# A change to a kernel

A Trainium2 kernel in raw Bass. Each change is traced through the code before it is run; then its result is given, and at the end why.

## The inputs

From the reference program:

~~~python
kernel_name = 'mk_seq_preln_d1_jaxref_r8_221f88'
~~~

The reference program's inputs, by name, type and shape:

~~~text
L0_attn_x: float32 [4, 1024, 128]
L0_attn_dn_g: float32 [128]
L0_attn_dn_b: float32 [128]
L0_attn_gates_w: float32 [128, 384]
L0_attn_gates_b: float32 [384]
L0_attn_lr_w: float32 [128, 1]
L0_attn_lr_b: float32 [1]
L0_attn_out_w: float32 [128, 128]
L0_attn_out_b: float32 [128]
L0_attn_mn_g: float32 [128]
L0_attn_mn_b: float32 [128]
L0_attn_w1: float32 [128, 128]
L0_attn_b1: float32 [128]
L0_attn_w2: float32 [128, 128]
L0_attn_b2: float32 [128]
L0_ffn_gate_w: float32 [8, 128]
L0_ffn_expert_w: float32 [8, 128, 128]
~~~

## The kernel

This version passes the check below. Parts that the changes do not touch are left out, as marked.

~~~python
from contextlib import ExitStack
import concourse.bass as bass
from concourse import mybir
P = 128
Q = 32
EPS = 1e-5
ALU = mybir.AluOpType
ACT = mybir.ActivationFunctionType
AX_X = mybir.AxisListType.X
AX_XY = mybir.AxisListType.XY
F32 = mybir.dt.float32
I32 = mybir.dt.int32
def delta_block_kernel(
    nc: bass.Bass,
    x: bass.AP, dn_g: bass.AP, dn_b: bass.AP, gates_w: bass.AP, gates_b: bass.AP,
    lr_w: bass.AP, lr_b: bass.AP, out_w: bass.AP, out_b: bass.AP,
    mn_g: bass.AP, mn_b: bass.AP, w1: bass.AP, b1: bass.AP, w2: bass.AP, b2: bass.AP,
    gate_w: bass.AP, expert_w: bass.AP,
    out: bass.AP,
):
    NS, L, C = x.shape
    E, F, _ = expert_w.shape
    T = L // P
    NB = P // Q
    TN = T * NS
    NG = 2
    TG = T // NG
    GN = TG * NS
    VW = C + 1
    EH = E // 2
    KW = Q // 2
    assert C == P and F == P and NS == 4 and TN == Q and E == 8 and GN == KW
    PARTS = ((0, 1), (1, 2), (2, 3), (3, 4), (4, 6), (6, 8))
    PART = [j for j, (lo, hi) in enumerate(PARTS) for _ in range(lo, hi)]
    ALL, LOW, HIGH = (0, 1, 2, 3), (0, 1), (2, 3)
    XH_POOL = [(), (0,)] + [LOW] * (TG - 2) + [(0, 1, 2)] * TG
    XH_ACT = [LOW, (2,)] + [(2,)] * (TG - 2) + [()] * TG
    XH_DVE = [HIGH, (1, 3)] + [(3,)] * (T - 2)
    x_v = x.rearrange("n (t p) c -> p t n c", p=P)
    out_v = out.rearrange("n (t p) c -> p t n c", p=P)
    with ExitStack() as ctx:
        def sb(name, shape, dtype=F32):
            return ctx.enter_context(nc.sbuf_tensor(name, shape, dtype))
        def sem(name):
            return ctx.enter_context(nc.semaphore(name))
        ps = ctx.enter_context(nc.psum_tensor("ps", [P, 8, 512], F32))
        def tiles(bank):
            return ps[:, bank, :].rearrange("p (n c) -> p n c", n=NS)
        def rows(t):
            return t.rearrange("p n c -> p (n c)")
        ident = sb("ident", [P, P])
        cent = sb("cent", [P, P])
        epsc, onec = sb("epsc", [P, 1]), sb("onec", [P, 1])
        oner = sb("oner", [1, P])
        pm = sb("pm", [P, 2])
        wall, gall = sb("wall", [P, 3 * C + 1]), sb("gall", [P, 3 * C + 1])
        ball = sb("ball", [1, 3 * C + 1])
        bob = sb("bob", [P, C])
        bmean = sb("bmean", [P, P])
        wvc, wqT = sb("wvc", [P, VW]), sb("wqT", [P, C])
        wo, w1s, w2s, b2s = sb("wo", [P, C]), sb("w1s", [P, C]), sb("w2s", [P, C]), sb("b2s", [P, C])
        cols = sb("cols", [P, 8])
        dng, dnb, bkc, mng, mnb, b1c, dgb, kb = [cols[:, j:j + 1] for j in range(8)]
        vec = [sb(f"vec{j}", [3, P]) for j in range(2)]
        gw = sb("gw", [E, C])
        gwT = sb("gwT", [P, E])
        ew = sb("ew", [P, E, C])
        ewT, ewC = sb("ewT", [P, E, F]), sb("ewC", [P, E * F + E])
        PLACE = (1, 0) + tuple(range(2, E))
        COLS = [slice(0, E + F)] + [slice(E + e * F, E + min(e + 2, E) * F) for e in range(1, E, 2)]
        x_all = sb("x_all", [P, T, NS, C])
        h_all = sb("h_all", [P, T, NS, C])
        xnT_all = sb("xnT_all", [P, T, NS, P])
        kT_all = sb("kT_all", [P, T, NS, P])
        k_all = sb("k_all", [P, T, NS, C])
        v_all = sb("v_all", [P, T, NS, VW])
        gg_all = sb("gg_all", [P, T, NS, P])
        tt_all = sb("tt_all", [P, T, NS, P])
        da_all = sb("da_all", [2 * Q, T, NS, 2 * Q])
        st = sb("st", [P, 3, T, NS, 6])
        mv = sb("mv", [P, 3, T, NS, 2])
        ab, sd = sb("ab", [P, T, 2, NS]), sb("sd", [P, T, 2, NS])
        rr, nb = sb("rr", [P, T, 2, NS]), sb("nb", [P, T, 2, NS])
        sd2, rr2 = sb("sd2", [P, 2, T, NS]), sb("rr2", [P, 2, T, NS])
        nb2 = sb("nb2", [P, T, NS])
        ACT_STATS = range(T - 1, T)
        xm, xv = sb("xm", [P, T, NS]), sb("xv", [P, T, NS])
        gd = [sb(f"gd{g}", [P, GN, Q]) for g in range(NG)]
        lt, lts = sb("lt", [P, Q, Q]), sb("lts", [P, Q, Q])
        xi = [sb(f"xi{g}", [P, Q, KW]) for g in range(NG)]
        prod = sb("prod", [P, 2, Q * KW // 4 + Q])
        rd = sb("rd", [P, Q])
        nkl = [sb(f"nkl{g}", [P, Q]) for g in range(NG)]
        nk = [sb(f"nk{g}", [P, Q]) for g in range(NG)]
        d_all = [sb(f"d_all{g}", [P, GN, Q]) for g in range(NG)]
        dT_all = [sb(f"dT_all{g}", [P, GN, Q]) for g in range(NG)]
        yT = [sb(f"yT{s}", [P, NS, Q]) for s in range(2)]
        y64 = [sb(f"y64{s}", [2 * Q, NS, 2 * Q]) for s in range(2)]
        rv = sb("rv", [P, NS, C])
        ww = [sb(f"ww{s}", [P, NS, 2 * C]) for s in range(2)]
        sm = sb("sm", [P, NS, C])
        xh = h_all
        mm, mw, gn = gg_all[:, 0], gg_all[:, 1], gg_all[:, 2]
        tn = [k_all[:, 0], k_all[:, 1]]
        tT = [k_all[:, 2], k_all[:, 3]]
        hid = [k_all[:, 4], k_all[:, 5]]
        x1T = [kT_all[:, 0], kT_all[:, 1]]
        sel = [kT_all[:, 2], kT_all[:, 3]]
        mx = [sb(f"mx{s}", [P, NS]) for s in range(2)]
        mask = [sb(f"mask{s}", [P, NS, E], I32) for s in range(2)]
        x_loaded = [sem(f"x_loaded{t}") for t in range(T)]
        x_half = sem("x_half")
        ew_loaded = [sem(f"ew_loaded{q}") for q in range(2)]
        g_loaded, k_loaded, v_loaded, w_loaded, e_loaded = (sem("g_loaded"), sem("k_loaded"), sem("v_loaded"),
                                                            sem("w_loaded"), sem("e_loaded"))
        zeroed, ident_ready, cent_ready, consts_ready, xi_ready, da_clear, pm_ready, row_ready = (
            sem("zeroed"), sem("ident_ready"), sem("cent_ready"), sem("consts_ready"), sem("xi_ready"),
            sem("da_clear"), sem("pm_ready"), sem("row_ready"))
        tt_clear, bo_ready = sem("tt_clear"), sem("bo_ready")
        cols_mm, cols_ready, last_cols = sem("cols_mm"), sem("cols_ready"), sem("last_cols")
        scaled_k, scaled_w, dgb_ready, kb_mm, kb_ready, wv_mm, wv_ready = (
            sem("scaled_k"), sem("scaled_w"), sem("dgb_ready"), sem("kb_mm"), sem("kb_ready"), sem("wv_mm"), sem("wv_ready"))
        stats_done, mv_done, ab_done, sd_done = sem("stats_done"), sem("mv_done"), sem("ab_done"), sem("sd_done")
        rr_done, nb_done = sem("rr_done"), sem("nb_done")
        first_ab, first_sd, first_rr = sem("first_ab"), sem("first_sd"), sem("first_rr")
        xh_pool, xh_act, xh_dve, xT_mm, xnT_ready = (sem("xh_pool"), sem("xh_act"), sem("xh_dve"), sem("xT_mm"),
                                                     sem("xnT_ready"))
        kT_mm, kT_ready, v_mm, v_ready = sem("kT_mm"), sem("kT_ready"), sem("v_mm"), sem("v_ready")
        k_mm, k_ready, g_mm, g_ready = sem("k_mm"), sem("k_ready"), sem("g_mm"), sem("g_ready")
        gd_sent = [sem(f"gd_sent{g}") for g in range(NG)]
        gd_copied, gd_act, gd_pool = sem("gd_copied"), sem("gd_act"), sem("gd_pool")
        lt_done, rd_done, nkl_done, elim = sem("lt_done"), sem("rd_done"), sem("nkl_done"), sem("elim")
        dT_done, d_done, nk_done = sem("dT_done"), sem("d_done"), sem("nk_done")
        odd_sent, zero_sent, two_sent, rest_sent = [[sem(f"{name}_sent{g}") for g in range(NG)]
                                                    for name in ("odd", "zero", "two", "rest")]
        wq_mm, wq_ready, gate_mm, gate_ready = sem("wq_mm"), sem("wq_ready"), sem("gate_mm"), sem("gate_ready")
        ewT_mm, ewT_ready, ewC_mm, ewC_ready, ewC_done = (sem("ewT_mm"), sem("ewT_ready"), sem("ewC_mm"), sem("ewC_ready"),
                                                          sem("ewC_done"))
        tt_act, tt_pool = sem("tt_act"), sem("tt_pool")
        ya_mm, yb_mm, za_mm, zb_mm, y64_mm, t12_mm = (sem("ya_mm"), sem("yb_mm"), sem("za_mm"), sem("zb_mm"),
                                                      sem("y64_mm"), sem("t12_mm"))
        ya_ready, za_ready, y64_ready = sem("ya_ready"), sem("za_ready"), sem("y64_ready")
        yb_ready, zb_ready, t12_ready = [[sem(f"{name}_ready{g}") for g in range(2)] for name in ("yb", "zb", "t12")]
        ks_mm, rv_ready, w_mm, w_ready, lrw_ready = (sem("ks_mm"), sem("rv_ready"), sem("w_mm"), sem("w_ready"),
                                                     sem("lrw_ready"))
        s_mm, s_ready, m_mm = sem("s_mm"), sem("s_ready"), sem("m_mm")
        h_dve, h_pool, xb2_ready = sem("h_dve"), sem("h_pool"), sem("xb2_ready")
        lrw_last, mm_ready, mw_mm, gn_mm = sem("lrw_last"), sem("mm_ready"), sem("mw_mm"), sem("gn_mm")
        mw_ready, gn_ready = [[sem(f"{name}_ready{pair}") for pair in range(2)] for name in ("mw", "gn")]
        dl_mm, h2_ready, xb_ready = sem("dl_mm"), sem("h2_ready"), sem("xb_ready")
        hst_done, hmv_done, hsd_done, hrr_done, hnb_done = (sem("hst_done"), sem("hmv_done"), sem("hsd_done"),
                                                            sem("hrr_done"), sem("hnb_done"))
        tn_ready, tT_mm, tT_ready = sem("tn_ready"), sem("tT_mm"), sem("tT_ready")
        hid_mm, hid_ready, out_mm, x1_ready = sem("hid_mm"), sem("hid_ready"), sem("out_mm"), sem("x1_ready")
        x1T_mm, x1T_ready, max_done, mask_ready = (sem("x1T_mm"), sem("x1T_ready"), sem("max_done"),
                                                   sem("mask_ready"))
        xsum_done, xsq_done = sem("xsum_done"), sem("xsq_done")
        xst_done, xmv_done, xsd_done, xrr_done = sem("xst_done"), sem("xmv_done"), sem("xsd_done"), sem("xrr_done")
        ex_mm, picked, default_set, scaled, added, last_added, stored = (
            sem("ex_mm"), sem("picked"), sem("default_set"), sem("scaled"), sem("added"), sem("last_added"), sem("stored"))
        def parts(j):
            m, w = Q - 1 - j, j // 2 + 1
            top = m if m * w < Q else (m + 1) // 2
            return [(half, lo, hi) for half, lo, hi in ((0, j + 1, j + 1 + top), (1, j + 1 + top, Q)) if hi > lo]
        ELIM = 4 + sum(2 * len(parts(j)) for j in range(Q - 1))
        def part(j):
            w = COLS[j].stop - COLS[j].start
            return ps[:, 3 + j, 0:2 * w].rearrange("p (n c) -> p n c", n=2)
        def expert(e):
            lo = E if PLACE[e] == 0 else (PLACE[e] - 1) % 2 * F
            return part((PLACE[e] + 1) // 2)[:, :, lo:lo + F]
        block = ctx.enter_context(nc.Block())
        def earlier(eng, semaphore, value):
            if value > 0:
                eng.wait_ge(semaphore, value)
        def joined(eng, pair, t):
            if t > TG:
                eng.wait_ge(pair[1], t - TG)
            elif t > 0:
                eng.wait_ge(pair[0], t)
        def diagonal(t):
            return t[:, :, :].rearrange("p a b -> p (a b)")[:, 0:Q * Q:Q + 1]
        def span(of):
            return slice(of[0], of[-1] + 1)
        def upto(t, of):
            return NS * t + of[-1] + 1
        def by_block(t, g, r, b, lo=0, hi=TG):
            return t[r, TG * g + lo:TG * g + hi, :, Q * b:Q * b + Q].rearrange("p t n c -> p (t n) c")
        def both(n):
            return ps[:, 4 + n // 2, 2 * C * (n % 2):2 * C * (n % 2) + 2 * C]
        @block.sync
        def _(sp):
            sp.dma_start(x_all[:, 0, 0:2], x_v[:, 0, 0:2]).then_inc(x_loaded[0], 16)
            sp.dma_start(x_all[:, 0, 2:4], x_v[:, 0, 2:4]).then_inc(x_half, 16)
            ew_v = expert_w.rearrange("e f h -> f e h")
            for t in range(1, T):
                sp.dma_start(x_all[:, t], x_v[:, t]).then_inc(x_loaded[t], 16)
                if t < 3:
                    e = slice(E - EH * t, E - EH * (t - 1))
                    sp.dma_start(ew[:, e, :], ew_v[:, e, :]).then_inc(ew_loaded[t - 1], 16)
            for dst, src in ((wall[:, 0:C], gates_w[:, 0:C]), (wall[:, 2 * C:3 * C], gates_w[:, 2 * C:3 * C]),
                             (wall[:, 3 * C:3 * C + 1], lr_w), (ball[:, 0:3 * C], gates_b.unsqueeze(0)),
                             (ball[:, 3 * C:3 * C + 1], lr_b.unsqueeze(0))):
                sp.dma_start(dst, src).then_inc(v_loaded, 16)
            sp.dma_start(gw[:, :], gate_w).then_inc(e_loaded, 16)
            for dst, src in ((wo[:, :], out_w), (w1s[:, :], w1), (w2s[:, :], w2), (bob[:, :], out_b.partition_broadcast(P)),
                             (b2s[:, :], b2.partition_broadcast(P)), (vec[1][0:1, :], mn_g.unsqueeze(0)),
                             (vec[1][1:2, :], mn_b.unsqueeze(0)), (vec[1][2:3, :], b1.unsqueeze(0))):
                sp.dma_start(dst, src).then_inc(w_loaded, 16)
            for t in range(T):
                if t in (TG - 2, TG - 1):
                    continue
                sp.wait_ge(g_ready, t + 1)
                for b in range(NB):
                    r = slice(Q * b, Q * b + Q)
                    sp.dma_start(gd[t // TG][r, t % TG * NS:t % TG * NS + NS, :],
                                 gg_all[r, t, :, Q * b:Q * b + Q]).then_inc(gd_sent[t // TG], 16)
            sp.wait_ge(tt_clear, 2)
            for g in range(NG):
                def turned(b, lo):
                    r = slice(Q * b, Q * b + Q)
                    return by_block(tt_all, g, r, b, lo), dT_all[g][r, lo * NS:GN]
                def plain(b, lo):
                    r = slice(Q * b, Q * b + Q)
                    return by_block(da_all, g, r, b, lo), d_all[g][r, lo * NS:GN]
                sp.wait_ge(d_done, g + 1)
                dst, src = plain(1, 0)
                sp.dma_start(dst, src).then_inc(rest_sent[g], 16)
                sp.wait_ge(dT_done, g + 1)
                for (dst, src), sent in ((turned(2, 0), two_sent), (turned(1, 1), odd_sent), (turned(3, 1), odd_sent),
                                         (turned(0, 0), rest_sent), (plain(0, 1), zero_sent)):
                    sp.dma_start(dst, src).then_inc(sent[g], 16)
            for t in range(T - 1):
                sp.wait_ge(added, t + 1)
                sp.dma_start(out_v[:, t], x_all[:, t]).then_inc(stored, 16)
            sp.wait_ge(added, T)
            sp.dma_start(out_v[:, T - 1, 0:2], x_all[:, T - 1, 0:2]).then_inc(stored, 16)
            for n in HIGH:
# ... lines 239 to 242 left out
        def _(pool):
# ... lines 244 to 255 left out
            last.then_inc(tt_clear, 1)
            pool.wait_ge(xh_dve, len(XH_DVE[0]))
            for g in range(NG):
                nc.gpsimd.memset(xi[g][:], 0.0).then_inc(xi_ready, 1)
            for t in range(1, T):
                pool.wait_ge(rr_done, PART[t] + 1)
                for n in XH_POOL[t]:
                    nc.gpsimd.tensor_scalar(xh[:, t, n], x_all[:, t, n], mv[:, 0, t, n, 0:1], rr[:, t, 1, n:n + 1],
                                            ALU.subtract, ALU.mult).then_inc(xh_pool, 1)
                if t == TG:
                    pool.wait_ge(g_ready, TG - 1)
                    pool.wait_ge(xh_pool, sum(len(XH_POOL[i]) for i in range(t + 1)))
                    for b in LOW:
                        r = slice(Q * b, Q * b + Q)
# ... lines 270 to 272 left out
            nc.gpsimd.memset(da_all[0:Q, :, :, Q:2 * Q].rearrange("p t n c -> p (t n) c"), 0.0).then_inc(da_clear, 1)
            pool.wait_ge(xh_pool, sum(len(of) for of in XH_POOL))
            pool.wait_ge(d_done, 1)
            nc.gpsimd.tensor_copy(by_block(da_all, 0, slice(0, Q), 0, 0, 1), d_all[0][0:Q, 0:NS]).then_inc(tt_pool, 1)
# ... lines 277 to 295 left out
            def xb2_(t):
                pool.wait_ge(h_pool, t + 1)
                pool.wait_ge(h_dve, t + 1)
                nc.gpsimd.tensor_tensor(x_all[:, t], x_all[:, t], b2s[:, :].unsqueeze(1).broadcast_to([P, NS, C]),
                                        ALU.add).then_inc(xb2_ready, 1)
            def xb_(t, of=ALL):
                pool.wait_ge(h2_ready, upto(t, of))
                pool.wait_ge(xb2_ready, t + 1)
                nc.gpsimd.tensor_tensor(x_all[:, t, span(of)], x_all[:, t, span(of)], h_all[:, t, span(of)],
                                        ALU.add).then_inc(xb_ready, len(of))
            def add_(t):
                pool.wait_ge(scaled, t + 1)
                n = span(LOW if t == T - 1 else ALL)
                nc.gpsimd.tensor_tensor(x_all[:, t, n], x_all[:, t, n], sel[t % 2][:, n], ALU.add).then_inc(added, 1)
# ... lines 310 to 329 left out
        def _(act):
# ... lines 331 to 334 left out
            def root(j):
                lo, hi = PARTS[j]
                act.wait_ge(ab_done, j + 1)
                nc.scalar.activation(sd[:, lo:hi, 1], ab[:, lo:hi, 1], ACT.Sqrt).then_inc(sd_done, 1)
            def xh_(t):
                act.wait_ge(nb_done, PART[t] + 1)
                for n in XH_ACT[t]:
                    nc.scalar.activation(xh[:, t, n], x_all[:, t, n], ACT.Identity, bias=nb[:, t, 1, n:n + 1],
                                         scale=rr[:, t, 1, n:n + 1]).then_inc(xh_act, 1)
            def xnT_(t):
                act.wait_ge(xT_mm, t + 1)
                nc.scalar.activation(rows(xnT_all[:, t]), ps[:, 0, :], ACT.Identity, bias=onec[:, 0:1]).then_inc(xnT_ready, 1)
            def kT_(t):
                act.wait_ge(kT_mm, t + 1)
                nc.scalar.activation(rows(kT_all[:, t]), ps[:, 1, :], ACT.Identity, bias=kb).then_inc(kT_ready, 1)
            def k_(t):
                act.wait_ge(k_mm, t + 1)
                nc.scalar.copy(rows(k_all[:, t]), ps[:, 4 + t // TG, :]).then_inc(k_ready, 1)
            def last_blocks():
                t = TG - 1
                act.wait_ge(g_mm, t + 1)
                for b in (2, 3):
                    r = slice(Q * b, Q * b + Q)
                    last = nc.scalar.copy(gd[0][r, t * NS:GN, :], tiles(2 + t % 2)[r, :, Q * b:Q * b + Q])
                last.then_inc(gd_act, 1)
            def gg_(t):
                act.wait_ge(g_mm, t + 1)
                if t == TG - 1:
                    act.wait_ge(gd_copied, 1)
                nc.scalar.copy(rows(gg_all[:, t]), ps[:, 2 + t % 2, :]).then_inc(g_ready, 1)
                if t == TG - 2:
                    act.wait_ge(g_ready, t + 1)
                    r = slice(3 * Q, 4 * Q)
                    nc.scalar.copy(gd[0][r, t * NS:t * NS + NS, :], gg_all[r, t, :, 3 * Q:4 * Q]).then_inc(gd_act, 1)
            def v_(t):
                b = 4 if t == T - 1 else 2 * (t % 2)
                act.wait_ge(v_mm, t + 1)
                nc.scalar.copy(v_all[:, t].rearrange("p (b n) c -> p b (n c)", b=2), ps[:, b:b + 2, 0:2 * VW]).then_inc(v_ready, 1)
            def nkl_(g):
                act.wait_ge(lt_done, g + 1)
                nc.scalar.activation(nkl[g][:], diagonal(lt), ACT.Sqrt).then_inc(nkl_done, 1)
# ... lines 376 to 412 left out
            def ewT_(q):
                act.wait_ge(ewT_mm, q + 1)
                nc.scalar.copy(ewT[:, EH * q:EH * q + EH, :].rearrange("p e f -> p (e f)"), ps[:, 6 + q, :]).then_inc(ewT_ready, 1)
            def wq_():
                act.wait_ge(wq_mm, 1)
                nc.scalar.copy(gwT[:], ps[:, 5, 320:320 + E])
                nc.scalar.copy(wqT[:], ps[:, 5, 192:192 + C]).then_inc(wq_ready, 1)
                nc.scalar.copy(cols[:, 3:6], ps[:, 5, 16:19]).then_inc(last_cols, 1)
            def gate_():
                act.wait_ge(gate_mm, 1)
                nc.scalar.copy(ewC[:, 0:E], ps[:, 5, 328:328 + E]).then_inc(gate_ready, 1)
            def ewC_(q):
                act.wait_ge(ewC_mm, q + 1)
                lo = E + EH * F * q
                nc.scalar.copy(ewC[:, lo:lo + EH * F], ps[:, 6 + q, :]).then_inc(ewC_ready, 1)
            def plain_place(g):
                act.wait_ge(d_done, g + 1)
                nc.scalar.copy(by_block(da_all, g, slice(0, Q), 0, 0, 1), d_all[g][0:Q, 0:NS]).then_inc(tt_act, 1)
            def odd_place(g):
                act.wait_ge(dT_done, g + 1)
                act.wait_ge(tt_clear, 2)
                for b in (1, 3)[:g + 1]:
                    r = slice(Q * b, Q * b + Q)
                    last = nc.scalar.copy(by_block(tt_all, g, r, b, 0, 1), dT_all[g][r, 0:NS])
                last.then_inc(tt_act, 1)
            def ya(t):
                act.wait_ge(ya_mm, t + 1)
                nc.scalar.copy(yT[t % 2][0:Q].rearrange("p n c -> p (n c)"), ps[0:Q, 6, 0:NS * Q]).then_inc(ya_ready, 1)
            def yb(t):
                act.wait_ge(yb_mm, t + 1)
                nc.scalar.copy(yT[t % 2][2 * Q:3 * Q].rearrange("p n c -> p (n c)"),
                               ps[2 * Q:3 * Q, 7, 0:NS * Q]).then_inc(yb_ready[0], 1)
            def za(t):
                act.wait_ge(za_mm, t + 1)
                nc.scalar.mul(tt_all[0:Q, t, :, Q:2 * Q], ps[0:Q, 6, NS * Q:2 * NS * Q].rearrange("p (n c) -> p n c", n=NS), -1.0)
                nc.scalar.mul(da_all[Q:2 * Q, t, :, 0:Q],
                              ps[Q:2 * Q, 6, 2 * NS * Q:3 * NS * Q].rearrange("p (n c) -> p n c", n=NS), -1.0).then_inc(za_ready, 1)
            def zb(t):
                act.wait_ge(zb_mm, t + 1)
                nc.scalar.mul(tt_all[2 * Q:3 * Q, t, :, 3 * Q:4 * Q],
                              ps[2 * Q:3 * Q, 7, NS * Q:2 * NS * Q].rearrange("p (n c) -> p n c", n=NS),
                              -1.0).then_inc(zb_ready[0], 1)
            def y64_(t):
                act.wait_ge(y64_mm, t + 1)
                nc.scalar.copy(rows(y64[t % 2][:, :, :]), ps[0:2 * Q, 7, 0:2 * NS * Q]).then_inc(y64_ready, 1)
            def t12(t):
                act.wait_ge(t12_mm, t + 1)
                nc.scalar.mul(tt_all[0:2 * Q, t, :, 2 * Q:4 * Q],
                              ps[0:2 * Q, 7, 2 * NS * Q:4 * NS * Q].rearrange("p (n c) -> p n c", n=NS),
                              -1.0).then_inc(t12_ready[0], 1)
            def rv0(n):
                act.wait_ge(nk_done, 1)
                act.wait_ge(v_ready, 1)
                nc.scalar.mul(rv[:, n], v_all[:, 0, n, 0:C], nk[0][:, n:n + 1]).then_inc(rv_ready, 1)
# ... lines 467 to 497 left out
            def w_(t, n):
                act.wait_ge(w_mm, t * NS + n + 1)
                nc.scalar.copy(ww[t % 2][:, n, 0:C], ps[:, n, C:2 * C]).then_inc(w_ready, 1)
            def lrw(t, n):
                act.wait_ge(w_ready, t * NS + n + 1)
                nc.scalar.mul(ww[t % 2][:, n, C:2 * C], ww[t % 2][:, n, 0:C], v_all[:, t, n, C:VW]).then_inc(lrw_ready, 1)
            def s_(t, pair):
                act.wait_ge(s_mm, 2 * t + pair + 1)
                nc.scalar.copy(sm[:, 2 * pair:2 * pair + 2],
                               ps[:, 4 + pair, :].rearrange("p (n c) -> p n c", n=2)[:, :, 0:C]).then_inc(s_ready, 1)
# ... lines 508 to 564 left out
            def hroot(t, of=ALL):
                act.wait_ge(hmv_done, upto(t, of))
                nc.scalar.activation(sd2[:, 0, t, span(of)], mv[:, 1, t, span(of), 1], ACT.Sqrt,
                                     bias=epsc[:, 0:1]).then_inc(hsd_done, len(of))
            def xsum(t):
                act.wait_ge(x1_ready, NS * (t + 1))
                for n in range(NS):
                    last = nc.scalar.activation(rv[:, n], x_all[:, t, n], ACT.Identity, scale=-1.0 / C, accum_out=xm[:, t, n:n + 1])
                last.then_inc(xsum_done, 1)
            def xsq(t):
                act.wait_ge(xsum_done, t - ACT_STATS[0] + 1)
                for n in range(NS):
                    last = nc.scalar.activation(rv[:, n], x_all[:, t, n], ACT.Square, bias=xm[:, t, n:n + 1],
                                                accum_out=xv[:, t, n:n + 1])
                last.then_inc(xsq_done, 1)
            def xroot(t):
                if t in ACT_STATS:
                    act.wait_ge(xsq_done, t - ACT_STATS[0] + 1)
                    nc.scalar.activation(sd2[:, 1, t], xv[:, t], ACT.Sqrt, bias=epsc[:, 0:1], scale=1.0 / C).then_inc(xsd_done, 1)
                    return
                act.wait_ge(xmv_done, t + 1)
                nc.scalar.activation(sd2[:, 1, t], mv[:, 2, t, :, 1], ACT.Sqrt, bias=epsc[:, 0:1]).then_inc(xsd_done, 1)
            def tn_(t, of):
                act.wait_ge(hnb_done, upto(t, of))
                earlier(act, tT_mm, NS * (t - 1))
                for n in of:
                    nc.scalar.activation(tn[t % 2][:, n], h_all[:, t, n], ACT.Identity, bias=nb2[:, t, n:n + 1],
                                         scale=rr2[:, 0, t, n:n + 1]).then_inc(tn_ready, 1)
            def tT_(t, of=ALL, bank=1):
                act.wait_ge(tT_mm, upto(t, of))
                earlier(act, hid_mm, NS * (t - 1))
                nc.scalar.activation(rows(tT[t % 2][:, span(of)]), rows(tiles(bank)[:, span(of)]), ACT.Identity, bias=mnb,
                                     scale=mng).then_inc(tT_ready, len(of))
            def hid_(t, of=ALL, bank=2):
                act.wait_ge(hid_mm, upto(t, of))
                earlier(act, out_mm, NS * (t - 1))
                nc.scalar.activation(rows(hid[t % 2][:, span(of)]), rows(tiles(bank)[:, span(of)]), ACT.Relu,
                                     bias=b1c).then_inc(hid_ready, len(of))
            def x1T_(t, of=ALL, bank=1):
                act.wait_ge(x1T_mm, upto(t, of))
                nc.scalar.copy(rows(x1T[t % 2][:, span(of)]), rows(tiles(bank)[:, span(of)])).then_inc(x1T_ready, len(of))
            def default(t, pair):
                i = 2 * t + pair
                act.wait_ge(ex_mm, len(COLS) * i + 2)
                earlier(act, added, t - 1)
                nc.scalar.copy(sel[t % 2][:, 2 * pair:2 * pair + 2], expert(0)).then_inc(default_set, 1)
            def scale(t, of=ALL):
                act.wait_ge(picked, (E - 1) * (2 * t + of[-1] // 2 + 1))
                act.wait_ge(xrr_done, t + 1)
                for n in of:
                    last = nc.scalar.mul(sel[t % 2][:, n], sel[t % 2][:, n], rr2[:, 1, t, n:n + 1])
                last.then_inc(scaled, 1)
# ... lines 617 to 657 left out
        def _(dve):
# ... lines 659 to 665 left out
            def stats(t):
                dve.wait_ge(x_loaded[t], 16)
                for n in range(NS):
                    if t == 0 and n == 2:
                        dve.wait_ge(x_half, 16)
                    last = nc.vector.bn_stats(st[:, 0, t, n], x_all[:, t, n])
                last.then_inc(stats_done, 1)
            def aggr(j):
                lo, hi = PARTS[j]
                dve.wait_ge(stats_done, hi)
                for t in range(lo, hi):
                    for n in range(NS):
                        last = nc.vector.bn_aggr(mv[:, 0, t, n], st[:, 0, t, n])
                last.then_inc(mv_done, 1)
                dve.wait_ge(mv_done, j + 1)
                nc.vector.tensor_scalar(ab[:, lo:hi, 1], mv[:, 0, lo:hi, :, 1], 1.0 + EPS, EPS * EPS, ALU.mult,
                                        ALU.add).then_inc(ab_done, 1)
            def scales(j):
                lo, hi = PARTS[j]
                dve.wait_ge(sd_done, j + 1)
                nc.vector.reciprocal(rr[:, lo:hi, 1], sd[:, lo:hi, 1]).then_inc(rr_done, 1)
                if lo < TG:
                    dve.wait_ge(rr_done, j + 1)
                    nc.vector.scalar_tensor_tensor(nb[:, lo:hi, 1], mv[:, 0, lo:hi, :, 0], -1.0, rr[:, lo:hi, 1],
                                                   ALU.mult, ALU.mult).then_inc(nb_done, 1)
            def xh_(t):
                dve.wait_ge(rr_done, PART[t] + 1)
                for n in XH_DVE[t]:
                    nc.vector.tensor_scalar(xh[:, t, n], x_all[:, t, n], mv[:, 0, t, n, 0:1], rr[:, t, 1, n:n + 1],
                                            ALU.subtract, ALU.mult).then_inc(xh_dve, 1)
# ... lines 696 to 787 left out
            def plain_(g):
                dve.wait_ge(elim, ELIM * (g + 1))
                nc.vector.transpose(d_all[g][:].rearrange("p t (k q) -> p k q t", q=2),
                                    xi[g][:].rearrange("p r k -> p k r")).then_inc(d_done, 1)
            def turned(g):
                dve.wait_ge(d_done, g + 1)
                nc.vector.transpose(dT_all[g][:].rearrange("p t r -> p (t r)"),
                                    d_all[g][:].rearrange("p t r -> p (t r)")).then_inc(dT_done, 1)
            def norms(g):
                dve.wait_ge(nkl_done, g + 1)
                nc.vector.transpose(nk[g][:], nkl[g][:]).then_inc(nk_done, 1)
            def yb(t):
                dve.wait_ge(yb_mm, t + 1)
                nc.vector.tensor_copy(yT[t % 2][2 * Q:3 * Q].rearrange("p n c -> p (n c)"),
                                      ps[2 * Q:3 * Q, 7, 0:NS * Q]).then_inc(yb_ready[1], 1)
            def zb(t):
                dve.wait_ge(zb_mm, t + 1)
                nc.vector.tensor_scalar(tt_all[2 * Q:3 * Q, t, :, 3 * Q:4 * Q],
                                        ps[2 * Q:3 * Q, 7, NS * Q:2 * NS * Q].rearrange("p (n c) -> p n c", n=NS), -1.0, None,
                                        ALU.mult).then_inc(zb_ready[1], 1)
            def t12(t):
                dve.wait_ge(t12_mm, t + 1)
                nc.vector.tensor_scalar(tt_all[0:2 * Q, t, :, 2 * Q:4 * Q],
                                        ps[0:2 * Q, 7, 2 * NS * Q:4 * NS * Q].rearrange("p (n c) -> p n c", n=NS), -1.0, None,
                                        ALU.mult).then_inc(t12_ready[1], 1)
            def rv_(t, n):
                at = t % TG * NS + n
                dve.wait_ge(ks_mm, (t - 1) * NS + n + 1)
                nc.vector.scalar_tensor_tensor(rv[:, n], v_all[:, t, n, 0:C], nk[t // TG][:, at:at + 1], ps[:, n, 0:C],
                                               ALU.mult, ALU.subtract).then_inc(rv_ready, 1)
            def h_(t):
                for n in HIGH:
                    last = nc.vector.tensor_scalar(h_all[:, t, n], x_all[:, t, n], mv[:, 0, t, n, 0:1], rr[:, t, 0, n:n + 1],
                                                   ALU.subtract, ALU.mult)
                last.then_inc(h_dve, 1)
            def rv_all(t):
                for n in range(NS):
                    rv_(t, n)
# ... lines 826 to 875 left out
            def h2_(t, of=ALL, bank=0):
                dve.wait_ge(dl_mm, upto(t, of))
                dve.wait_ge(h_pool, t + 1)
                dve.wait_ge(h_dve, t + 1)
                nc.vector.tensor_tensor(h_all[:, t, span(of)], tiles(bank)[:, span(of)], h_all[:, t, span(of)],
                                        ALU.add).then_inc(h2_ready, len(of))
            def hstats(t, of=ALL):
                dve.wait_ge(h2_ready, upto(t, of))
                for n in of:
                    last = nc.vector.bn_stats(st[:, 1, t, n], h_all[:, t, n])
                last.then_inc(hst_done, len(of))
            def haggr(t, of=ALL):
                dve.wait_ge(hst_done, upto(t, of))
                for n in of:
                    last = nc.vector.bn_aggr(mv[:, 1, t, n], st[:, 1, t, n])
                last.then_inc(hmv_done, len(of))
            def hscale(t, of=ALL):
                dve.wait_ge(hsd_done, upto(t, of))
                nc.vector.reciprocal(rr2[:, 0, t, span(of)], sd2[:, 0, t, span(of)]).then_inc(hrr_done, len(of))
            def hbias(t, of=ALL):
                dve.wait_ge(hrr_done, upto(t, of))
                nc.vector.scalar_tensor_tensor(nb2[:, t, span(of)], mv[:, 1, t, span(of), 0], -1.0, rr2[:, 0, t, span(of)],
                                               ALU.mult, ALU.mult).then_inc(hnb_done, len(of))
            def x1_(t, of=ALL, bank=2):
                dve.wait_ge(out_mm, upto(t, of))
                dve.wait_ge(xb_ready, upto(t, of))
                nc.vector.tensor_tensor(x_all[:, t, span(of)], tiles(bank)[:, span(of)], x_all[:, t, span(of)],
                                        ALU.add).then_inc(x1_ready, len(of))
            def xstats(t, of):
                dve.wait_ge(x1_ready, upto(t, of))
                for n in of:
                    last = nc.vector.bn_stats(st[:, 2, t, n], x_all[:, t, n])
                last.then_inc(xst_done, len(of))
            def xaggr(t):
                dve.wait_ge(xst_done, NS * (t + 1))
                for n in range(NS):
                    last = nc.vector.bn_aggr(mv[:, 2, t, n], st[:, 2, t, n])
                last.then_inc(xmv_done, 1)
            def xscale(t):
                dve.wait_ge(xsd_done, t + 1)
                nc.vector.reciprocal(rr2[:, 1, t], sd2[:, 1, t]).then_inc(xrr_done, 1)
            def choose(t, pair):
                i = 2 * t + pair
                of = slice(2 * pair, 2 * pair + 2)
                scores = part(0)[:, :, 0:E]
                dve.wait_ge(ex_mm, len(COLS) * i + 1)
                nc.vector.tensor_reduce(mx[t % 2][:, of], scores, AX_X, ALU.max).then_inc(max_done, 1)
                dve.wait_ge(max_done, i + 1)
                nc.vector.tensor_tensor(mask[t % 2][:, of], scores, mx[t % 2][:, of].unsqueeze(2).broadcast_to([P, 2, E]),
                                        ALU.is_equal).then_inc(mask_ready, 1)
            def pick(t, pair, j):
                e, i = j + 1, 2 * t + pair
                n = slice(2 * pair, 2 * pair + 2)
                if j == 0:
                    dve.wait_ge(mask_ready, i + 1)
                    dve.wait_ge(default_set, i + 1)
                else:
                    dve.wait_ge(picked, (E - 1) * i + j)
                dve.wait_ge(ex_mm, len(COLS) * i + (PLACE[e] + 1) // 2 + 1)
                nc.vector.copy_predicated(
                    sel[t % 2][:, n], mask[t % 2][:, n, E - 1 - e].unsqueeze(2).broadcast_to([P, 2, F]),
                    expert(e)).then_inc(picked, 1)
# ... lines 938 to 1017 left out
        def _(pe):
            def turn(bank, src, ready, of=ALL, by=1):
                for n in of:
                    last = nc.tensor.transpose(tiles(bank)[:, n], src(n), ident[:])
                last.then_inc(ready, by)
            def four(bank, lhsT, rhs, ready, of=ALL, by=1):
                for n in of:
                    last = nc.tensor.matmul(tiles(bank)[:, n], lhsT(n), rhs(n), start=True, stop=True)
                last.then_inc(ready, by)
            def xT_(t):
                for of, done in ((XH_ACT, xh_act), (XH_DVE, xh_dve), (XH_POOL, xh_pool)):
                    earlier(pe, done, sum(len(of[i]) for i in range(t + 1)))
                earlier(pe, xnT_ready, t)
                turn(0, lambda n: xh[:, t, n], xT_mm)
            def kT_(t):
                pe.wait_ge(xnT_ready, t + 1)
                earlier(pe, kT_ready, t)
                nc.tensor.matmul(ps[:, 1, :], gall[:, C:2 * C], rows(xnT_all[:, t]), start=True, stop=True).then_inc(kT_mm, 1)
            def k_(t):
                pe.wait_ge(kT_ready, t + 1)
                earlier(pe, k_ready, t)
                turn(4 + t // TG, lambda n: kT_all[:, t, n], k_mm)
            def gram(t):
                pe.wait_ge(kT_ready, t + 1)
                earlier(pe, g_ready, t - 1)
                four(2 + t % 2, lambda n: kT_all[:, t, n], lambda n: kT_all[:, t, n], g_mm)
            def v_(t, of=ALL):
                b = 4 if t == T - 1 else 2 * (t % 2)
                earlier(pe, v_ready, t - 1)
                for n in of:
                    last = nc.tensor.matmul(ps[:, b + n // 2, VW * (n % 2):VW * (n % 2) + VW], xnT_all[:, t, n], wvc[:],
                                            start=True, stop=True)
                if NS - 1 in of:
                    last.then_inc(v_mm, 1)
            def folded(dst, of, ready):
                nc.tensor.matmul(dst, cent[:], gall[:, of], start=True, stop=False)
                nc.tensor.matmul(dst, bmean[:], wall[:, of], start=False, stop=False)
                nc.tensor.matmul(dst, oner[:], ball[:, of], start=False, stop=True).then_inc(ready, 1)
            def unread(count):
                for _ in range(count):
                    nc.tensor.matmul(ps[:, 7, 0:P], ident[:], ident[:], start=True, stop=True)
            def columns(j, at, ready):
                nc.tensor.transpose(ps[:, 5, at:at + 3], vec[j][:], ident[0:3, 0:3]).then_inc(ready, 1)
            def ewT_(q):
                pe.wait_ge(ew_loaded[q], 16)
                turn(6 + q, lambda n: ew[:, E - 1 - PLACE[EH * q + n]], ewT_mm)
            def wq_():
                pe.wait_ge(e_loaded, 16)
                dst = ps[:, 5, 192:192 + C]
                nc.tensor.matmul(dst, gall[:, 0:C], cent[:], start=True, stop=False)
                nc.tensor.matmul(dst, wall[:, 0:C], bmean[:], start=False, stop=False)
                nc.tensor.matmul(dst, ball[:, 0:C], oner[:], start=False, stop=True)
                nc.tensor.transpose(ps[:, 5, 320:320 + E], gw[:], ident[0:E, 0:E])
                pe.wait_ge(w_loaded, 16 * 8)
                columns(1, 16, wq_mm)
            def gate_():
                pe.wait_ge(wq_ready, 1)
                pe.wait_ge(last_cols, 1)
                nc.tensor.matmul(ps[:, 5, 328:328 + E], cent[:], gwT[:], start=True, stop=True).then_inc(gate_mm, 1)
            def ewC_(q):
                pe.wait_ge(ewT_ready, q + 1)
                nc.tensor.matmul(ps[:, 6 + q, :], cent[:], ewT[:, EH * q:EH * q + EH, :].rearrange("p e f -> p (e f)"),
                                 start=True, stop=True).then_inc(ewC_mm, 1)
# ... lines 1081 to 1120 left out
            def y64_(t):
                joined(pe, zb_ready, t + 1)
                joined(pe, t12_ready, t)
                pe.wait_ge(two_sent[t // TG], 16)
                for n in range(NS):
                    last = nc.tensor.matmul(ps[0:2 * Q, 7, 2 * n * Q:2 * (n + 1) * Q], gg_all[2 * Q:4 * Q, t, n, 0:2 * Q],
                                            tt_all[2 * Q:4 * Q, t, n, 2 * Q:4 * Q], start=True, stop=True)
                last.then_inc(y64_mm, 1)
            def t12(t):
                pe.wait_ge(y64_ready, t + 1)
                pe.wait_ge(za_ready, t + 1)
                pe.wait_ge(da_clear, 1)
                pe.wait_ge(rest_sent[t // TG], 16 * 2)
                for n in range(NS):
                    last = nc.tensor.matmul(ps[0:2 * Q, 7, 2 * (NS + n) * Q:2 * (NS + n + 1) * Q], da_all[:, t, n],
                                            y64[t % 2][:, n], start=True, stop=True)
                last.then_inc(t12_mm, 1)
# ... lines 1138 to 1193 left out
            def ks(t, n):
                pe.wait_ge(s_ready, 2 * (t - 1) + n // 2 + 1)
                nc.tensor.matmul(ps[:, n, 0:C], kT_all[:, t, n], sm[:, n], start=True, stop=True).then_inc(ks_mm, 1)
            def w_(t, n):
                pe.wait_ge(rv_ready, t * NS + n + 1)
                if n == 0:
                    joined(pe, t12_ready, t + 1)
                nc.tensor.matmul(ps[:, n, C:2 * C], tt_all[:, t, n], rv[:, n], start=True, stop=True).then_inc(w_mm, 1)
# ... lines 1202 to 1214 left out
            FIRST, SECOND = slice(0, C), slice(C, 2 * C)
# ... lines 1216 to 1252 left out
            def delta(t, of=ALL, bank=0):
                earlier(pe, h2_ready, (0, 0, 0, 2, 4, 8, 16, 28)[t])
                four(bank, lambda n: xnT_all[:, t, n], lambda n: gn[:, n], dl_mm, of, len(of))
            def tT_(t, of=ALL, bank=1):
                pe.wait_ge(tn_ready, upto(t, of))
                earlier(pe, x1T_ready, NS * t)
                turn(bank, lambda n: tn[t % 2][:, n], tT_mm, of, len(of))
            def hid_(t, of=ALL, bank=2):
                pe.wait_ge(tT_ready, upto(t, of))
                earlier(pe, x1_ready, NS * t)
                nc.tensor.matmul(rows(tiles(bank)[:, span(of)]), w1s[:], rows(tT[t % 2][:, span(of)]), start=True,
                                 stop=True).then_inc(hid_mm, len(of))
            def out_(t, of=ALL, bank=2):
                pe.wait_ge(hid_ready, upto(t, of))
                four(bank, lambda n: hid[t % 2][:, n], lambda n: w2s[:], out_mm, of, len(of))
            def x1T_(t, of=ALL, bank=1):
                pe.wait_ge(x1_ready, upto(t, of))
                pe.wait_ge(tT_ready, upto(t, of))
                turn(bank, lambda n: x_all[:, t, n], x1T_mm, of, len(of))
            def experts(t, pair, *which):
                i = 2 * t + pair
                pe.wait_ge(x1T_ready, NS * t + 2 * pair + 2)
                for j in which:
                    earlier(pe, picked, (E - 1) * (i - 1) + min(max(1, 2 * j), E - 1))
                    for n in range(2):
                        last = nc.tensor.matmul(part(j)[:, n], x1T[t % 2][:, 2 * pair + n], ewC[:, COLS[j]], start=True, stop=True)
                    last.then_inc(ex_mm, 1)
# ... lines 1280 to 1321 left out
_INS = ["x", "dn_g", "dn_b", "gates_w", "gates_b", "lr_w", "lr_b", "out_w", "out_b", "mn_g", "mn_b", "w1", "b1", "w2", "b2"]
def kernel(**inputs):
# ... lines 1324 to 1329 left out
    for name in [f"L0_attn_{n}" for n in _INS] + ["L0_ffn_gate_w", "L0_ffn_expert_w"]:
        a = _np.ascontiguousarray(inputs[name])
        arrays[f"in_{name}_dram"] = a
        args.append(nc.dram_tensor(f"in_{name}_dram", a.shape, _mybir.dt.from_np(a.dtype), kind="ExternalInput").ap())
    shape = inputs["L0_attn_x"].shape
    args.append(nc.dram_tensor("out_dram", shape, _mybir.dt.float32, kind="ExternalOutput").ap())
# ... lines 1336 to 1339 left out
~~~

## The check

Each version is built for the chip and then run in the instruction-level simulator with its race detector on. The run must end, and the outputs must be finite and agree with the reference within bounds. A version can fail by a data race, a semaphore race, a deadlock, NaN or inf, wrong values, a read of memory that it has not written, or a refusal by the build. The simulator fills memory that was never written with NaN and refuses most reads of bytes that still belong to an earlier tile.

## Change 1, to the kernel above

~~~diff
--- before.py
+++ after.py
@@ -33,9 +33,9 @@
     PARTS = ((0, 1), (1, 2), (2, 3), (3, 4), (4, 6), (6, 8))
     PART = [j for j, (lo, hi) in enumerate(PARTS) for _ in range(lo, hi)]
     ALL, LOW, HIGH = (0, 1, 2, 3), (0, 1), (2, 3)
-    XH_POOL = [(), (0,)] + [LOW] * (TG - 2) + [(0, 1, 2)] * TG
+    XH_POOL = [(), (0,)] + [LOW] * (TG - 1) + [(0, 1, 2)] * (TG - 1)
     XH_ACT = [LOW, (2,)] + [(2,)] * (TG - 2) + [()] * TG
-    XH_DVE = [HIGH, (1, 3)] + [(3,)] * (T - 2)
+    XH_DVE = [HIGH, (1, 3)] + [(3,)] * (TG - 2) + [HIGH] + [(3,)] * (TG - 1)
     x_v = x.rearrange("n (t p) c -> p t n c", p=P)
     out_v = out.rearrange("n (t p) c -> p t n c", p=P)
     with ExitStack() as ctx:
~~~

### Trace

1. The diff has one hunk with two changed table lines.
 - `XH_POOL`: `[LOW] * (TG - 2) + [(0, 1, 2)] * TG` becomes `[LOW] * (TG - 1) + [(0, 1, 2)] * (TG - 1)`. It touches the Pool writes of `xh` (that is, `h_all`) and the counts on `xh_pool`.
 - `XH_DVE`: `[(3,)] * (T - 2)` becomes `[(3,)] * (TG - 2) + [HIGH] + [(3,)] * (TG - 1)`. It touches the Vector writes of `xh` and the counts on `xh_dve`.
 - `XH_ACT` stays. No shape, bank or semaphore name changes.

2. Values. `TN == Q` with `NS == 4` gives T = 8 and TG = 4.
 - Pool old: (), (0), (0,1), (0,1), then (0,1,2) four times. New: (), (0), (0,1), (0,1), (0,1), then (0,1,2) three times, eight entries.
 - Vector old: (2,3), (1,3), then (3) six times. New: (2,3), (1,3), (3), (3), (2,3), (3), (3), (3), eight entries.
 - ACT: (0,1), (2), (2), (2), then () four times.
 Does each t cover heads 0..3 exactly once? t=0: ACT 0,1 and Vector 2,3. t=1: Pool 0, ACT 2, Vector 1,3. t=2 and 3: Pool 0,1, ACT 2, Vector 3. t=4: Pool 0,1, Vector 2,3. t=5..7: Pool 0,1,2, Vector 3. There is no hole and no double write; the only move is head 2 of t=4, from Pool to Vector.

3. Counts the transposes wait for: `earlier(pe, done, sum(len(of[i]) for i in range(t + 1)))`, with each instruction incrementing by 1.
 - Pool cumulative: 0, 1, 3, 5, 7, 10, 13, 16. The old total was 17.
 - Vector cumulative: 2, 4, 5, 6, 8, 9, 10, 11. The old total was 10.
 - ACT: 2, 3, 4, 5, then 5 on.
 For t=4, PE waits for `xh_act` 5, `xh_dve` 8, `xh_pool` 7. Value 8 on `xh_dve` arrives only after both heads of t=4, since Vector alone increments it in printed code and its queue is strict FIFO. The transpose of head 2 therefore reads finished bytes.

4. Could a Pool wait now ask for 17 where only 16 arrive? At t = TG the wait is `sum(len(XH_POOL[i]) for i in range(t + 1))` = 7, and Pool has issued 0+1+2+2+2 = 7 by then. After the loop, `sum(len(of) for of in XH_POOL)` = 16, equal to the issued total. `pool.wait_ge(xh_dve, len(XH_DVE[0]))` still asks for 2. All three follow the tables. Left-out lines may hold other waits on these semaphores; nothing printed uses a literal.

5. Are inputs of the new Vector instruction ready? It reads `x_all[:, 4, 2]`, `mv[:, 0, 4, 2, 0:1]` and `rr[:, 4, 1, 2:3]`.
 - `PART` is 0,1,2,3,4,4,5,5, so `dve.wait_ge(rr_done, PART[t] + 1)` waits for 5 at t=4. The fifth increment is the reciprocal over `lo:hi` = 4:6, which covers all four heads.
 - `mv` for t=4 was finished at `mv_done` 5, waited on by Vector in `aggr(4)`.
 - `x_all[:, 4]` was waited for by `dve.wait_ge(x_loaded[t], 16)` in `stats(4)`.
 The same-engine reads thus sit behind completion semaphores, which matters because the Trainium skill (VectorE: DVE Perf Modes) warns that the DRAIN alone does not make such a read safe.

6. Who overwrites those bytes later? `h_(t)` on Vector writes `h_all[:, t, 2]` and `[.., 3]`. The read by the PE transpose in between has exactly the ordering head 3 of t=4 already depends on; its caller order lies in partly omitted code. `x_all[:, 4]` is next rewritten by `xb2_(4)` after `pool.wait_ge(h_dve, t + 1)`. That increment comes from a later Vector instruction that overwrites the same `h_all` head, so the new read of `x_all` has finished. This closes both write-after-read questions.

7. Does Pool lose an ordering it supplied? The removed instruction carried no wait of its own. Pool still executes `pool.wait_ge(rr_done, PART[t] + 1)` for t=4, and its gram copies still wait for `g_ready` TG-1 = 3. Those three grams take their data from t=0..2 only, and Pool has issued its heads up to t=4 before that wait, so likely no cycle forms.

8. Is a deadlock possible on Vector? Its `xh_(4)` already ran for head 3 behind the same wait; head 2 adds one instruction and no wait.

9. Legality: `tensor_scalar` on a [128, 128] fp32 SBUF operand with two fp32 pointer scalars, all from partition 0, is the form head 3 uses. There are not two SBUF tensor inputs, so it cannot be the first instruction of a quadrant-hazard pair, and as the second it is no different from head 3. Contention with Pool over the shared port pair costs time only. Subtract then multiply is the same arithmetic, so values agree.

10. Weighing: no printed line yields a fault. The riskiest new access is the Vector write of `xh[:, 4, 2]` read by the PE transpose, closed by the `xh_dve` wait of 8. The residual risk is an omitted line that fixes a count. The forecast is a pass.

Verdict before the run: it passes the check (chance of passing: 95 in 100).

### Result

The version passed the check.

## Why change 1 passed

A near version deadlocked:

~~~text
DeadlockException: Deadlock detected!
simulate(): machine quiescent with 12 timeline(s) still parked — deadlock:
  Core 0: PE is stuck at I-2489 (EventSemaphore, just before kernel.py:1021): xh_act (Sem146) is 5 and must be >= 6. Everything found on this core that adds to it has run; ACT I-337 (Activation, kernel.py:342) is the last in program order.
  Core 0: DVE is stuck at I-1088 (TensorCopy, kernel.py:740): g_mm (Sem156) is 3 and must be >= 4. PE I-2500 (Matmult, kernel.py:1025) would add 1, but comes 10 instructions after I-2489, where PE is stuck; 4 more instructions would add to it.
[cut]
~~~

From that version to this one:

~~~diff
--- before.py
+++ after.py
@@ -35,6 +35,6 @@
     ALL, LOW, HIGH = (0, 1, 2, 3), (0, 1), (2, 3)
     XH_POOL = [(), (0,)] + [LOW] * (TG - 1) + [(0, 1, 2)] * (TG - 1)
-    XH_ACT = [LOW, (2,)] + [(2,)] * (TG - 1) + [()] * (TG - 1)
-    XH_DVE = [HIGH, (1, 3)] + [(3,)] * (T - 2)
+    XH_ACT = [LOW, (2,)] + [(2,)] * (TG - 2) + [()] * TG
+    XH_DVE = [HIGH, (1, 3)] + [(3,)] * (TG - 2) + [HIGH] + [(3,)] * (TG - 1)
     x_v = x.rearrange("n (t p) c -> p t n c", p=P)
     out_v = out.rearrange("n (t p) c -> p t n c", p=P)
~~~

Each head of `xh[:, t, n]` must be written by an engine that really issues it, because PE waits for the summed table: `earlier(pe, done, sum(len(of[i]) for i in range(t + 1)))`. At t=4 this version asks for `xh_act` 5, `xh_dve` 8 and `xh_pool` 7. Head 2 goes to Vector, whose table already had `(3,)` at t=4, so its `xh_(4)` runs and `for n in XH_DVE[t]:` emits the extra instruction with its increment. The line that keeps it right is `XH_ACT = [LOW, (2,)] + [(2,)] * (TG - 2) + [()] * TG`, which leaves ACT nothing from t=4 on.

The near version gave t=4 head 2 to ACT. PE then needed 2+1+1+1+1 = 6 on `xh_act`, but the message shows 5 and says everything found that adds to it has run, I-337 last. So no ACT instruction was emitted for t=4; the ACT call list is in left-out lines. The printed `if lo < TG:` agrees: `nb`, the bias ACT needs, is made only for t<4. DVE waiting for `g_mm` 4 is downstream, since I-2500 follows stuck I-2489. The rule comes from the code's wait and the message: a summed wait needs an emitted increment for every table entry.

On a chip. No chip run of this version is shown, and a pass in the simulator leaves that open.

The trace in hindsight. The forecast was right. Step 3 decided it, with steps 2 and 5: the sums 7, 8 and 5 recount correctly, and Vector already had work at t=4. Step 6 is false where it says the `h_dve` increment comes from an instruction "that overwrites the same `h_all` head": `last.then_inc(h_dve, 1)` sits on head 3, the last of `HIGH`, while the moved work is head 2. It is still a later instruction of the same in-order Vector queue. Steps 4 and 6 leaned partly on left-out lines for other waits and caller order; the pass settles those doubts for the simulator only. The trace never named the danger of an engine with no call or no `nb` past t=3.

To carry over. When a work-split table moves an item to another engine and a wait sums that table, check that the receiving engine really issues that iteration and that its inputs, such as a bias made only under a condition, exist there.
